# A change to a kernel

A Trainium2 kernel in raw Bass. Each change is traced through the code before it is run; then its result is given, and at the end why.

## The inputs

From the reference program:

~~~python
kernel_name = 'mk_gnn_preln_d1_gnn_r32_a978c8'
~~~

The reference program's inputs, by name, type and shape:

~~~text
x: float32 [3125, 64]
src: int32 [100000]
dst: int32 [100000]
edge_attr_64: float32 [100000, 64]
L0_gnn_enc_node_w: float32 [64, 64]
L0_gnn_enc_node_b: float32 [64]
L0_gnn_enc_edge_w: float32 [64, 64]
L0_gnn_enc_edge_b: float32 [64]
L0_gnn_ln_g: float32 [4, 64]
L0_gnn_ln_b: float32 [4, 64]
L0_gnn_mlp1_w: float32 [4, 64, 128]
L0_gnn_mlp1_b: float32 [4, 128]
L0_gnn_mlp_ln_g: float32 [4, 128]
L0_gnn_mlp_ln_b: float32 [4, 128]
L0_gnn_mlp2_w: float32 [4, 128, 64]
L0_gnn_mlp2_b: float32 [4, 64]
L0_gnn_t: float32 [4]
~~~

## The kernel

This version passes the check below. Parts that the changes do not touch are left out, as marked.

~~~python
import concourse.bass as bass
from concourse import mybir
from contextlib import ExitStack
F32 = mybir.dt.float32
BF16 = mybir.dt.bfloat16
I32 = mybir.dt.int32
U32 = mybir.dt.uint32
ALU = mybir.AluOpType
ACT = mybir.ActivationFunctionType
AX = mybir.AxisListType
N, H, E, L = 3125, 64, 100000, 4
H2 = 2 * H
# ... lines 13 to 15 left out
P = 128
SUB = 4
CH = P * SUB
NCH = 98
HALF = NCH * CH
HALF_AT = E - HALF
# ... lines 22 to 25 left out
NP, NK = 125, 25
# ... lines 27 to 32 left out
ECOLS = E // NP
HB = 10
NHB = ECOLS // HB
assert NHB % 2 == 0 and NHB * HB == ECOLS and NHB <= NCH - 4
SB = 500
NSB = E // SB
# ... lines 39 to 44 stand in the diff
        ctx.enter_context(nc.allow_non_contiguous_dma(reason="columns of parameters"))
        def sb(name, shape, dt=F32):
            return ctx.enter_context(nc.sbuf_tensor(name, shape, dt))
        def pb(name, shape, dt=F32):
            return ctx.enter_context(nc.psum_tensor(name, shape, dt))
        def sem(name):
            return ctx.enter_context(nc.semaphore(name))
# ... lines 52 to 64 stand in the diff
        t_all = sb("t_all", [P, L])
        enc_wb = sb("enc_wb", [H + 1, H])
        w1b = sb("w1b", [H + 1, L, H2])
        w2_all = sb("w2_all", [H2, L, H])
# ... lines 69 to 71 left out
        zero_row = sb("zero_row", [1, 2 * H])
        lng_all = sb("lng_all", [NP, L, H])
        lnb_all = sb("lnb_all", [NP, L, H])
        t_now = sb("t_now", [P, 1])
        w1_now = sb("w1_now", [H + 1, H2])
        w2_now = sb("w2_now", [H2, H])
        g1_now = sb("g1_now", [H2, 1])
# ... lines 79 to 85 stand in the diff
        seam_fall = sb("seam_fall", [H, 1])
# ... lines 87 to 95 stand in the diff
        rex = sb("rex", [P, CH])
        M = two("M", [P, CH + 1])
        S = two("S", [P, CH])
        W = two("W", [P, CH])
        sw_out = two("sw_out", [P, 2, SUB, 2, H])
# ... lines 101 to 123 left out
        fall_sb = sb("fall_sb", [NCH, 2, CH], BF16)
# ... lines 125 to 127 left out
        hi_b = sb("hi_b", [NP, ECOLS], BF16)
        lo_b = sb("lo_b", [NP, ECOLS], BF16)
        count_i = sb("count_i", [NP, NP], I32)
        count_b = sb("count_b", [NP, NP], BF16)
        hot_hi = two("hot_hi", [NP, HB, NP], BF16)
        hot_lo = two("hot_lo", [NP, HB, NK], BF16)
        hist = sb("hist", [NP, NK])
        hist_sum = sb("hist_sum", [NP, 1])
# ... lines 136 to 138 left out
        seam_col = sb("seam_col", [NP, 1])
        seam_row = sb("seam_row", [1, 4])
        seam_dst = sb("seam_dst", [H, 2], I32)
        drops = sb("drops", [NCH, 2, CH])
        drop_col = sb("drop_col", [NCH, 1])
        drop_flag = sb("drop_flag", [1, 1])
        unsorted_i = sb("unsorted_i", [1, 1], I32)
# ... lines 146 to 156 stand in the diff
        row_count = sb("row_count", [NP, 1])
        rank_row = sb("rank_row", [1, SB], I32)
        rank_cols = sb("rank_cols", [NP, ECOLS], I32)
        src_cols = sb("src_cols", [NP, ECOLS], I32)
# ... lines 161 to 164 left out
        zeros_b = sb("zeros_b", [NP, NP], BF16)
# ... lines 166 to 169 left out
        pA = pb("pA", [P, CH])
        pH = pb("pH", [P, CH])
        pX = [pb(f"pX{s}", [P, CH]) for s in range(2)]
        pR = [pb(f"pR{s}", [P, CH]) for s in range(2)]
        pT = [pb(f"pT{s}", [P, CH]) for s in range(2)]
        par_in = sem("par_in")
        dst_in = sem("dst_in")
# ... lines 177 to 183 stand in the diff
        block_in, block_seen, rank_summed, rank_mm, rank_ready, rank_stored, rank_base, rank_base_mm = (
            sem(n) for n in ("block_in", "block_seen", "rank_summed", "rank_mm", "rank_ready", "rank_stored", "rank_base", "rank_base_mm"))
        cols_in, move_in, move_ready, moved, move_free, resorted_in = (
            sem(n) for n in ("cols_in", "move_in", "move_ready", "moved", "move_free", "resorted_in"))
# ... lines 188 to 200 stand in the diff
        m_done = sem("m_done")
        d_done = sem("d_done")
        du_done = sem("du_done")
        ex_done = sem("ex_done")
        rex_done = sem("rex_done")
        sw_done = sem("sw_done")
        back_tp = sem("back_tp")
        back_sb = sem("back_sb")
# ... lines 209 to 223 left out
        sp_passed, pool_passed, pe_passed = (sem(f"{n}_passed") for n in ("sp", "pool", "pe"))
        N_PAR = 2 + 9 + 4 + 2
        def done(turn):
            return turn + (1 + PRE)
        def value(engine, v):
            return v if isinstance(v, int) else engine.snap(v)
        def edge_rows(ap, h, first):
            return ap[bass.ds(first, CH), :].rearrange("(p t) c -> p t c", t=SUB)
        block = ctx.enter_context(nc.Block())
        @block.sync
        def _(sp):
            sp.dma_start(x_in[:, :, :], x.rearrange("(p k) c -> p k c", k=NK)).then_inc(x_loaded, 16)
            def load_windows(table, signal):
                for h in range(2):
                    first = h * HALF_AT
                    sp.dma_start(dst_win[:, h, 1:], table[first:first + HALF].rearrange("(q j) -> q j", j=CH)).then_inc(signal, 16)
# ... lines 240 to 246 stand in the diff
            with sp.If(unsorted != 0):
                sp.sem_inc(rank_stored, 16)
# ... lines 249 to 260 left out
                sp.dma_start(src_cols[:, :], src.rearrange("(p c) -> p c", c=ECOLS)).then_inc(cols_in, 16)
                with sp.Fori(0, ECOLS) as c:
                    sp.wait_ge(move_free, c + 1)
# ... lines 264 to 331 stand in the diff
                q = value(sp, l * (NCH // 2))
                for s in range(2):
                    sp.wait_ge(sw_stored[s], q * 32 + 32 * (NCH // 2 + 1))
                    sp.wait_ge(m_stored[s], q * 16 + 16 * (NCH // 2 + 1))
                sp.sem_inc(sp_passed, 1)
                sp.dma_start(seam_m[:, 1:2], max_cols[:, bass.ds(seam_at, 1)]).then_inc(seam_in, 16)
                seam_row_ap = sw_rows[bass.ds(seam_at + HALF, 1), :].rearrange("o (s c) -> c (o s)", s=2)
                sp.dma_start(seam_sw1[:, :], seam_row_ap).then_inc(seam_in, 16)
                sp.wait_ge(seam_done, l + 1)
                sp.dma_start(sw_rows[bass.ds(seam_at + HALF, 1), :].rearrange("o (s c) -> c (o s)", s=2),
                             seam_sw[:, :]).then_inc(seam_stored, 16)
# ... lines 343 to 371 stand in the diff
            unsorted = pool.value_load(unsorted_i[0:1, 0:1], min_val=0, max_val=1)
            with pool.If(unsorted != 0):
                pool.sem_inc(move_free, 1)
                with pool.Fori(0, ECOLS) as c:
                    pool.wait_ge(move_in, c * 16 + 16)
                    pool.wait_ge(move_ready, c + 1)
                    pool.sem_inc(pool_passed, 1)
                    for table, rows in ((attr_sorted, move_attr), (src_sorted, move_src), (dst_sorted, move_dst)):
                        pool.indirect_dma_start(table, bass.IndirectOffsetOnAxis(move_rank[:, :].bitcast(U32), 0),
# ... lines 381 to 400 stand in the diff
                    for k in range(k0, k0 + w):
# ... lines 402 to 408 stand in the diff
        def _(act):
            for h in range(2):
                rows = slice(h * H, h * H + H)
                act.dma_start(edge_b2[rows, :], edge_b[:, None]).then_inc(par_in, 16)
            act.dma_start(t_all[:, :], t[None, :].to_broadcast([P, L])).then_inc(par_in, 16)
# ... lines 414 to 436 left out
            act.sem_inc(r_done, PRE)
            act.sem_inc(u_done, PRE)
            act.sem_inc(ex_done, PRE)
            act.sem_inc(back_sb, 2 * PRE)
            act.sem_inc(node_t_sb, PRE)
# ... lines 442 to 485 stand in the diff
                def to_sb(j):
                    act.wait_ge(node_tp, done(G0 + j))
                    act.wait_ge(y_mm, done(G0 + (j - 2)))
                    w = GROUPS[j][1]
                    act.activation(node_t[j % 2][0:H, 0:w * NP], (pA, pH)[j % 2][0:H, 0:w * NP], ACT.Copy).then_inc(node_t_sb, 1)
# ... lines 491 to 519 left out
                for j in range(NG + 1):
# ... lines 521 to 524 left out
                    if j + 2 < NG:
# ... lines 526 to 532 stand in the diff
        def _(pe):
            pe.wait_ge(consts, 8)
# ... lines 535 to 555 left out
            with pe.If(unsorted != 0):
                pe.wait_ge(rank_base, 1)
                pe.matmul(pH[0:NP, 0:1], below[:, :], row_count[:, :], start=True, stop=True).then_inc(rank_base_mm, 1)
                with pe.Fori(0, NSB) as b:
                    pe.wait_ge(rank_summed, b + 1)
                    pe.matmul(pT[0][0:1, 0:SB], ones_col[:, :], rank_part[:, :], start=True, stop=True).then_inc(rank_mm, 1)
            pe.sem_inc(attr_tp, PRE)
            pe.sem_inc(x_mm, PRE)
            pe.sem_inc(back_tp, 2 * PRE)
            pe.sem_inc(node_tp, PRE)
# ... lines 566 to 631 stand in the diff
                    pe.wait_ge(agg_done, done(G0 + j))
                    pe.wait_ge(node_t_sb, done(G0 + (j - 2)))
                    pe.sem_inc(pe_passed, 1)
                    for k in range(w):
                        last = pe.transpose((pA, pH)[j % 2][0:H, k * NP:(k + 1) * NP], agg[j % 2][:, k, :], ident[0:NP, 0:NP])
# ... lines 637 to 677 left out
        def _(dve):
# ... lines 679 to 709 left out
            for j, (k0, w) in enumerate(GROUPS):
                dve.wait_ge(enc_mm, j + 1)
                last = v.tensor_copy(z[:, k0:k0 + w, :], pX[j % 2][0:NP, 0:w * H].rearrange("p (k c) -> p k c", c=H))
                last.then_inc(enc_out, 1)
                if j == 0:
                    dve.wait_ge(order_tp, 1)
                    v.tensor_reduce(drop_flag[:, :], pT[0][0:1, 0:NCH], AX.X, ALU.max)
                    dve.drain()
# ... lines 718 to 724 stand in the diff
                v.memset(S[s][:, :], 0.0)
                v.memset(W[s][:, :], 0.0)
            dve.wait_ge(order_known, 1)
            unsorted = dve.value_load(unsorted_i[0:1, 0:1], min_val=0, max_val=1)
            with dve.If(unsorted != 0):
# ... lines 730 to 754 left out
                with dve.Fori(0, NSB) as b:
# ... lines 756 to 772 left out
                    v.tensor_copy(rank_row[:, :], pT[0][0:1, 0:SB]).then_inc(rank_ready, 1)
                dve.wait_ge(cols_in, 48)
                with dve.Fori(0, ECOLS) as c:
                    dve.wait_ge(move_free, c + 1)
# ... lines 777 to 788 stand in the diff
            v.tensor_scalar(seam_fall[:, :], seam_fall[:, :], FAR, None, ALU.mult)
# ... lines 790 to 810 left out
            def layer(l, first_layer=False):
# ... lines 812 to 817 left out
                v.tensor_copy(lng_now[:, :], lng_all[:, one, :].rearrange("p o n -> p (o n)"))
# ... lines 819 to 865 stand in the diff
                    v.tensor_reduce(hist_sum[:, :], hist[:, :], AX.X, ALU.add).then_inc(cum_step, 1)
                    v.memset(scr[:, :], 0.0)
# ... lines 868 to 873 stand in the diff
                    dve.drain()
                    v.tensor_scalar(scr[:, :], cum[:, :], float(HALF_AT), 1e9, ALU.is_le, ALU.mult)
# ... lines 876 to 887 left out
                    v.tensor_tensor(scr[:, :], scr[:, :], has_edges[:, :], ALU.mult)
                    dve.drain()
# ... lines 890 to 908 stand in the diff
                v.tensor_tensor(seam_m[:, 0:1], M[last_s][0:H, CUT_COL + 1:CUT_COL + 2], seam_fall[:, :], ALU.add)
# ... lines 910 to 999 left out
~~~

## The check

Each version is built for the chip and then run in the instruction-level simulator with its race detector on. The run must end, and the outputs must be finite and agree with the reference within bounds. A version can fail by a data race, a semaphore race, a deadlock, NaN or inf, wrong values, a read of memory that it has not written, or a refusal by the build. The simulator fills memory that was never written with NaN and refuses most reads of bytes that still belong to an earlier tile. The race detector takes semaphore waits and drains, with what follows from them, as order. Queue order serves between TensorE's matmuls and transposes, except in the row-tile case below; on another engine it does not order a compute instruction's write after an earlier compute instruction's read, whatever the distance. It also counts as data races, when nothing orders them, two engines on one PSUM bank and 32-partition quadrant, reads included; two matmuls from different row tiles of one tiling mode into one bank and quadrant; and two Pool instructions in which different Q7 cores both read or both write the same 16 partitions, the cores being counted from each operand's start partition. A wait on an engine's compute instruction covers its earlier compute instructions. Most reads of SBUF or PSUM bytes last written under another tensor's name are refused, padding included.

## Change 1, to the kernel above

~~~diff
--- before.py
+++ after.py
@@ -39,6 +39,12 @@
 assert NSB * SB == E
 EMPTY_ROW = 2 * HALF
 PRE = 2
+RING = 7
+USES = NCH // RING
+assert USES * RING == NCH
+AHEAD = RING - 1
+HOT_AT = 2
+assert HOT_AT + NHB + 4 < NCH
 def program(nc, x, src, dst, attr, enc_w, enc_b, edge_w, edge_b, ln_g, ln_b, w1, b1, g1, bb1, w2, b2, t, out):
     ctx = ExitStack()
     with ctx:
@@ -52,13 +58,13 @@
         z_rows = nc.dram_tensor("z_rows", (N, H), F32, kind="Internal").ap()
         sw_rows = nc.dram_tensor("sw_rows", (2 * HALF + 1, 2 * H), F32, kind="Internal").ap()
         max_cols = nc.dram_tensor("max_cols", (H, HALF), F32, kind="Internal").ap()
-        fall_rows = nc.dram_tensor("fall_rows", (2, HALF), BF16, kind="Internal").ap()
+        e_cols = nc.dram_tensor("e_cols", (NCH, P, CH), F32, kind="Internal").ap()
         rank_of = nc.dram_tensor("rank_of", (E,), I32, kind="Internal").ap()
         src_sorted = nc.dram_tensor("src_sorted", (E, 1), I32, kind="Internal").ap()
         dst_sorted = nc.dram_tensor("dst_sorted", (E, 1), I32, kind="Internal").ap()
         attr_sorted = nc.dram_tensor("attr_sorted", (E, H), F32, kind="Internal").ap()
         ident = sb("ident", [P, P])
-        half_sel = sb("half_sel", [2, P], BF16)
+        chunk_sel = sb("chunk_sel", [NCH, NCH], BF16)
         below = sb("below", [NP, NP])
         edge_w2 = sb("edge_w2", [P, P])
         edge_b2 = sb("edge_b2", [P, 1])
@@ -79,7 +85,8 @@
         bb1_now = sb("bb1_now", [H2, 1])
         lng_now = sb("lng_now", [NP, H])
         lnb_now = sb("lnb_now", [NP, H])
-        idx_in = [sb(f"idx_in{s}", [P, 2, SUB], I32) for s in range(2)]
+        src_win = sb("src_win", [NCH, 2, CH], I32)
+        idx_all = sb("idx_all", [P, 2, SUB, NCH], I32)
         row_idx = sb("row_idx", [NP, NK], I32)
         has_edges = sb("has_edges", [NP, NK])
         seam_end = sb("seam_end", [1, 1], I32)
@@ -87,9 +94,9 @@
         def two(name, shape, dt=F32):
             return [sb(f"{name}{s}", shape, dt) for s in range(2)]
         attr_in = two("attr_in", [P, SUB, 2, H])
-        fall_in = two("fall_in", [2, CH], BF16)
-        zsrc = two("zsrc", [P, SUB, 2, H])
-        attr_t = two("attr_t", [P, CH])
+        attr_t = sb("attr_t", [P, CH])
+        e_in = [sb(f"e_in{b}", [P, CH]) for b in range(RING)]
+        zsrc = [sb(f"zsrc{b}", [P, SUB, 2, H]) for b in range(RING)]
         r = two("r", [P, CH])
         du = two("du", [P, 2, CH])
         ex = two("ex", [P, 2, CH])
@@ -146,11 +153,11 @@
         node_i = sb("node_i", [NP, NK], I32)
         node_f = sb("node_f", [NP, NK])
         dst_all = sb("dst_all", [NP, SB], I32)
-        dst_all_f = sb("dst_all_f", [NP, SB])
-        is_node = sb("is_node", [NP, SB])
-        nth = sb("nth", [NP, SB])
-        rank_part = sb("rank_part", [NP, SB])
-        no_add = sb("no_add", [NP, SB])
+        dst_all_f = e_in[0][0:NP, 0:SB]
+        is_node = e_in[1][0:NP, 0:SB]
+        nth = e_in[2][0:NP, 0:SB]
+        rank_part = e_in[3][0:NP, 0:SB]
+        no_add = e_in[4][0:NP, 0:SB]
         ones_col = sb("ones_col", [NP, 1])
         block_count = sb("block_count", [NP, NK])
         next_rank = sb("next_rank", [NP, NK])
@@ -177,7 +184,8 @@
         x_loaded = sem("x_loaded")
         consts = sem("consts")
         dve_consts = sem("dve_consts")
-        fall_ready, fall_stored = sem("fall_ready"), sem("fall_stored")
+        fall_ready, zero_stored = sem("fall_ready"), sem("zero_stored")
+        src_in, src_f_ready, idx_tp, idx_ready = (sem(n) for n in ("src_in", "src_f_ready", "idx_tp", "idx_ready"))
         hot_ready, hot_used, hist_done, cum_step, cum_mm = (sem(n) for n in ("hot_ready", "hot_used", "hist_done", "cum_step", "cum_mm"))
         seam_known = sem("seam_known")
         order_step, order_tp, order_known = sem("order_step"), sem("order_tp"), sem("order_known")
@@ -188,13 +196,16 @@
         enc_in, enc_tp, enc_sb, enc_mm, enc_out = (sem(n) for n in ("enc_in", "enc_tp", "enc_sb", "enc_mm", "enc_out"))
         z_ready, z_stored = sem("z_ready"), sem("z_stored")
         layer_par = sem("layer_par")
-        idx_loaded = [sem(f"idx_loaded{s}") for s in range(2)]
-        loads = [sem(f"loads{s}") for s in range(2)]
-        gathered = [sem(f"gathered{s}") for s in range(2)]
+        attr_loaded = [sem(f"attr_loaded{s}") for s in range(2)]
+        e_loaded = [sem(f"e_loaded{b}") for b in range(RING)]
+        e_stored = [sem(f"e_stored{b}") for b in range(RING)]
+        gathered = [sem(f"gathered{b}") for b in range(RING)]
         m_stored = [sem(f"m_stored{s}") for s in range(2)]
         sw_stored = [sem(f"sw_stored{s}") for s in range(2)]
         attr_tp = sem("attr_tp")
         attr_sb = sem("attr_sb")
+        e_mm = sem("e_mm")
+        e_ready = sem("e_ready")
         x_mm = sem("x_mm")
         r_done = sem("r_done")
         u_done = sem("u_done")
@@ -240,7 +251,11 @@
                     tail = table[first:first + HALF - CH].rearrange("(q j) -> q j", j=CH)
                     sp.dma_start(dst_win[1:NCH, h, 0:1], tail[:, CH - 1:CH]).then_inc(signal, 16)
                 sp.dma_start(seam_dst[:, :], table[HALF_AT - 1:HALF_AT + 1][None, :].to_broadcast([H, 2])).then_inc(signal, 16)
+            def load_src(table, signal):
+                for h in range(2):
+                    sp.dma_start(src_win[:, h, :], table[h * HALF_AT:h * HALF_AT + HALF].rearrange("(q j) -> q j", j=CH)).then_inc(signal, 16)
             load_windows(dst, dst_in)
+            load_src(src, src_in)
             sp.dma_start(dst_cols[:, :], dst.rearrange("(p c) -> p c", c=ECOLS)).then_inc(cols_in, 16)
             sp.wait_ge(order_known, 1)
             unsorted = sp.value_load(unsorted_i[0:1, 0:1], min_val=0, max_val=1)
@@ -264,68 +279,61 @@
                     sp.sem_inc(sp_passed, 1)
                     sp.dma_start(move_attr[:, :], attr.rearrange("(p c) h -> p c h", c=ECOLS)[:, bass.ds(c, 1), :].rearrange("p o h -> p (o h)")).then_inc(move_in, 16)
                 sp.wait_ge(move_free, ECOLS + 1)
+                sp.wait_ge(src_in, 32)
                 load_windows(dst_sorted.rearrange("e o -> (e o)"), resorted_in)
-            def load(first_edge, s):
-                with sp.If(unsorted != 0):
-                    for h in range(2):
-                        sp.dma_start(attr_in[s][:, :, h, :], edge_rows(attr_sorted, h, first_edge + h * HALF_AT)).then_inc(loads[s], 16)
-                with sp.Else():
-                    for h in range(2):
-                        sp.dma_start(attr_in[s][:, :, h, :], edge_rows(attr, h, first_edge + h * HALF_AT)).then_inc(loads[s], 16)
-                sp.dma_start(fall_in[s][:, :], fall_rows[:, bass.ds(first_edge, CH)]).then_inc(loads[s], 16)
-            def load_idx(first_edge, s):
-                def load_from(table):
-                    for h in range(2):
-                        sp.dma_start(idx_in[s][:, h, :], table[bass.ds(first_edge + h * HALF_AT, CH)].rearrange("(p t) -> p t", t=SUB)).then_inc(idx_loaded[s], 16)
-                with sp.If(unsorted != 0):
-                    load_from(src_sorted.rearrange("e o -> (e o)"))
-                with sp.Else():
-                    load_from(src)
-            def store_m(first_edge, s, g):
-                sp.wait_ge(m_done, done(g))
-                sp.sem_inc(sp_passed, 1)
-                sp.dma_start(max_cols[:, bass.ds(first_edge, CH)], M[s][H:P, 1:CH + 1]).then_inc(m_stored[s], 16)
-            def store_sw(first_edge, s, g):
-                sp.wait_ge(back_sb, 2 * g + 2 * (1 + PRE))
-                for h in range(2):
-                    sp.dma_start(edge_rows(sw_rows, h, first_edge + h * HALF).rearrange("p t c -> p (t c)"),
-                                 sw_out[s][:, h, :, :, :].rearrange("p t s c -> p (t s c)")).then_inc(sw_stored[s], 16)
+                load_src(src_sorted.rearrange("e o -> (e o)"), resorted_in)
             for s in range(2):
                 sp.sem_inc(m_stored[s], 16)
                 sp.sem_inc(sw_stored[s], 32)
-                load_idx(s * CH, s)
+            def load_attr(table, c):
+                for h in range(2):
+                    sp.dma_start(attr_in[c % 2][:, :, h, :], edge_rows(table, h, h * HALF_AT + c * CH)).then_inc(attr_loaded[c % 2], 16)
+            def load_e(c):
+                sp.dma_start(e_in[c % RING][:, :], e_cols[c, :, :]).then_inc(e_loaded[c % RING], 16)
+            def store_m(g0, c):
+                sp.wait_ge(m_done, done(g0 + c))
+                sp.dma_start(max_cols[:, c * CH:(c + 1) * CH], M[c % 2][H:P, 1:CH + 1]).then_inc(m_stored[c % 2], 16)
+            def store_sw(g0, c):
+                sp.wait_ge(back_sb, 2 * g0 + 2 * (c + 1 + PRE))
+                for h in range(2):
+                    sp.dma_start(edge_rows(sw_rows, h, c * CH + h * HALF).rearrange("p t c -> p (t c)"),
+                                 sw_out[c % 2][:, h, :, :, :].rearrange("p t s c -> p (t s c)")).then_inc(sw_stored[c % 2], 16)
+            def first_layer(table):
+                for c in range(2):
+                    load_attr(table, c)
+                for c in range(NCH):
+                    if c + 2 < NCH:
+                        sp.wait_ge(attr_tp, done(c))
+                        load_attr(table, c + 2)
+                    sp.wait_ge(e_ready, c + 1)
+                    sp.dma_start(e_cols[c, :, :], e_in[c % RING][:, :]).then_inc(e_stored[c % RING], 16)
+                    if c >= 1:
+                        store_m(0, c - 1)
+                    if c >= 2:
+                        store_sw(0, c - 2)
+                for c in range(AHEAD):
+                    sp.wait_ge(e_stored[c], 16 * USES)
+                    sp.wait_ge(x_mm, done(NCH - RING + c))
+                    load_e(c)
             sp.wait_ge(z_ready, 1)
             sp.dma_start(z_rows.rearrange("(p k) c -> p k c", k=NK), z[:, :, :]).then_inc(z_stored, 16)
-            sp.wait_ge(fall_ready, 1)
-            for h in range(2):
-                sp.dma_start(fall_rows[h, :].rearrange("(q j) -> q j", j=CH), fall_sb[:, h, :]).then_inc(fall_stored, 16)
-            sp.dma_start(sw_rows[EMPTY_ROW:EMPTY_ROW + 1, :], zero_row[:, :]).then_inc(fall_stored, 16)
-            sp.wait_ge(fall_stored, 48)
-            for s in range(2):
-                load(s * CH, s)
-            def layer(l, seam_at):
-                def step(first, g, q, s, load_at=None, sw=True):
-                    at = first + 2 * CH if load_at is None else load_at
-                    sp.wait_ge(gathered[s], q * 128 + 128)
-                    sp.sem_inc(sp_passed, 1)
-                    load_idx(at, s)
-                    sp.wait_ge(attr_tp, done(g))
-                    sp.sem_inc(sp_passed, 1)
-                    load(at, s)
-                    store_m(first, s, g)
-                    if sw:
-                        store_sw(first - 3 * CH, 1 - s, g - 3)
-                g0, q0 = value(sp, l * NCH), value(sp, l * (NCH // 2))
-                for c in range(4):
-                    step(c * CH, g0 + c, q0 + c // 2, c % 2, sw=c >= 3)
-                with sp.Fori(2, NCH // 2 - 1) as i:
-                    first, g, q = sp.snap(i * (2 * CH)), sp.snap(g0 + i * 2), sp.snap(q0 + i)
-                    for s in range(2):
-                        step(first + s * CH, g + s, q, s)
+            sp.dma_start(sw_rows[EMPTY_ROW:EMPTY_ROW + 1, :], zero_row[:, :]).then_inc(zero_stored, 16)
+            with sp.If(unsorted != 0):
+                first_layer(attr_sorted)
+            with sp.Else():
+                first_layer(attr)
+            def next_layer(g0):
+                for c in range(NCH):
+                    sp.wait_ge(x_mm, done(g0 + (c - 1)))
+                    load_e((c + AHEAD) % NCH)
+                    if c >= 1:
+                        store_m(g0, c - 1)
+                    if c >= 2:
+                        store_sw(g0, c - 2)
+            def end_layer(l, g0, seam_at):
+                store_m(g0, NCH - 1)
                 for c in range(NCH - 2, NCH):
-                    step(c * CH, g0 + c, q0 + c // 2, c % 2, load_at=(c % 2) * CH)
-                for c in range(NCH - 3, NCH):
-                    store_sw(c * CH, c % 2, g0 + c)
+                    store_sw(g0, c)
                 if seam_at is None:
                     sp.wait_ge(seam_known, 1)
                     seam_at = sp.value_load(seam_end[0:1, 0:1], min_val=0, max_val=HALF - 1)
@@ -343,29 +351,29 @@
                 sp.wait_ge(z_ready, l + 2)
                 sp.dma_start(z_rows.rearrange("(p k) c -> p k c", k=NK), z[:, :, :]).then_inc(z_stored, 16)
                 return seam_at
-            seam_at = layer(0, None)
+            seam_at = end_layer(0, 0, None)
             with sp.Fori(1, L) as l:
-                layer(l, seam_at)
+                g0 = value(sp, l * NCH)
+                next_layer(g0)
+                end_layer(l, g0, seam_at)
             sp.wait_ge(z_stored, 16 * (L + 1))
             sp.wait_ge(out_ready, 1)
             sp.dma_start(out.rearrange("(p k) c -> p k c", k=NK), x_in[:, :, :]).then_inc(out_stored, 16)
-            for s in range(2):
-                sp.wait_ge(loads[s], 48 * (L * NCH // 2 + 1))
-                sp.wait_ge(idx_loaded[s], 32 * (L * NCH // 2 + 1))
+            for b in range(RING):
+                sp.wait_ge(e_loaded[b], 16 * ((L - 1) * USES + (1 if b < AHEAD else 0)))
             sp.wait_ge(out_stored, 16)
         @block.gpsimd
         def _(pool):
             pool.memset(ident[:, :], 0.0).then_inc(consts, 1)
             pool.memset(below[:, :], 0.0).then_inc(consts, 1)
-            pool.memset(half_sel[:, :], 0.0).then_inc(consts, 1)
+            pool.memset(chunk_sel[:, :], 0.0).then_inc(consts, 1)
             pool.wait_ge(consts, 3)
             pool.affine_select(out=ident[:, :], in_=ident[:, :], compare_op=ALU.not_equal, fill=1.0, base=0,
                                pattern=[[-1, P]], channel_multiplier=1).then_inc(consts, 1)
             pool.affine_select(out=below[:, :], in_=below[:, :], compare_op=ALU.is_ge, fill=1.0, base=0,
                                pattern=[[-1, NP]], channel_multiplier=1).then_inc(consts, 1)
-            pool.affine_select(out=half_sel[:, :].rearrange("p (m c) -> p m c", c=H),
-                               in_=half_sel[:, :].rearrange("p (m c) -> p m c", c=H), compare_op=ALU.not_equal,
-                               fill=1.0, base=0, pattern=[[-1, 2], [0, H]], channel_multiplier=1).then_inc(consts, 1)
+            pool.affine_select(out=chunk_sel[:, :], in_=chunk_sel[:, :], compare_op=ALU.not_equal, fill=1.0, base=0,
+                               pattern=[[-1, NCH]], channel_multiplier=1).then_inc(consts, 1)
             pool.iota(node_i[:, :], pattern=[[1, NK]], base=0, channel_multiplier=NK).then_inc(consts, 1)
             pool.iota(count_i[:, :], pattern=[[1, NP]], base=0, channel_multiplier=0).then_inc(consts, 1)
             pool.wait_ge(order_known, 1)
@@ -381,20 +389,20 @@
                                                 rows[:, :], None).then_inc(moved, 16)
                     pool.wait_ge(moved, c * 48 + 48)
                     pool.sem_inc(move_free, 1)
-            def layer(l):
+            pool.wait_ge(idx_ready, 2)
+            def layer(l, first_layer=False):
                 pool.wait_ge(z_stored, l * 16 + 16)
                 pool.sem_inc(pool_passed, 1)
-                with pool.Fori(0, NCH // 2) as i:
-                    g, q = pool.snap(l * NCH + i * 2), pool.snap(l * (NCH // 2) + i)
-                    for s in range(2):
-                        pool.wait_ge(x_mm, done(g + (s - 2)))
-                        pool.wait_ge(idx_loaded[s], q * 32 + 32)
+                g0 = value(pool, l * NCH)
+                for c in range(NCH):
+                    if c >= RING or not first_layer:
+                        pool.wait_ge(x_mm, done(g0 + (c - RING)))
                         pool.sem_inc(pool_passed, 1)
-                        for h in range(2):
-                            for t4 in range(SUB):
-                                pool.indirect_dma_start(
-                                    zsrc[s][:, t4, h, :], None, z_rows,
-                                    bass.IndirectOffsetOnAxis(idx_in[s][:, h, t4:t4 + 1].bitcast(U32), 0)).then_inc(gathered[s], 16)
+                    for h in range(2):
+                        for t4 in range(SUB):
+                            pool.indirect_dma_start(
+                                zsrc[c % RING][:, t4, h, :], None, z_rows,
+                                bass.IndirectOffsetOnAxis(idx_all[:, h, t4, c:c + 1].bitcast(U32), 0)).then_inc(gathered[c % RING], 16)
                 pool.wait_ge(seam_stored, l * 16 + 16)
                 pool.sem_inc(pool_passed, 1)
                 for j, (k0, w) in enumerate(GROUPS):
@@ -402,7 +410,7 @@
                         pool.indirect_dma_start(
                             node_sw[:, k, :, :].rearrange("p s c -> p (s c)"), None, sw_rows,
                             bass.IndirectOffsetOnAxis(row_idx[:, k:k + 1].bitcast(U32), 0)).then_inc(node_in[j], 16)
-            layer(0)
+            layer(0, first_layer=True)
             with pool.Fori(1, L) as l:
                 layer(l)
         @block.scalar
@@ -442,44 +450,46 @@
             act.sem_inc(sd1_done, PRE)
             act.sem_inc(hid_done, PRE)
             act.sem_inc(sd2_done, PRE)
-            def layer(l):
+            def layer(l, first_layer=False):
                 act.wait_ge(layer_par, l + 1)
-                def messages(s, g):
-                    act.wait_ge(attr_tp, done(g))
-                    act.activation(attr_t[s][:, :], pA[:, :], ACT.Copy).then_inc(attr_sb, 1)
-                    act.wait_ge(x_mm, done(g))
-                    act.wait_ge(rex_done, done(g - 2))
-                    act.activation(r[s][:, :], pX[s][:, :], ACT.Relu, bias=edge_b2[:, :]).then_inc(r_done, 1)
-                    act.wait_ge(r_done, done(g))
+                g0, q0 = value(act, l * NCH), value(act, l * (NCH // 2))
+                def attr_to_sb(c):
+                    act.wait_ge(attr_tp, done(c))
+                    act.activation(attr_t[:, :], pA[:, :], ACT.Copy).then_inc(attr_sb, 1)
+                def edge_embedding(c):
+                    act.wait_ge(e_mm, c + 1)
+                    if c >= RING:
+                        act.wait_ge(e_stored[c % RING], 16 * (c // RING))
+                    act.activation(e_in[c % RING][:, :], pA[:, :], ACT.Identity, bias=edge_b2[:, :]).then_inc(e_ready, 1)
+                def messages(c):
+                    s = c % 2
+                    act.wait_ge(x_mm, done(g0 + c))
+                    act.wait_ge(rex_done, done(g0 + (c - 2)))
+                    act.activation(r[s][:, :], pX[s][:, :], ACT.Relu).then_inc(r_done, 1)
+                    act.wait_ge(r_done, done(g0 + c))
                     act.activation(du[s][:, 1, :], r[s][:, :], ACT.Copy, scale=t_now[:, 0:1]).then_inc(u_done, 1)
-                def exps(s, g):
-                    act.wait_ge(du_done, done(g))
-                    act.activation(ex[s][:, :, :], du[s][:, :, :], ACT.Exp).then_inc(ex_done, 1)
-                def copy_out(s, g, q):
-                    act.wait_ge(sw_stored[s], q * 32 + 32)
+                def exps(c):
+                    act.wait_ge(du_done, done(g0 + c))
+                    act.activation(ex[c % 2][:, :, :], du[c % 2][:, :, :], ACT.Exp).then_inc(ex_done, 1)
+                def copy_out(c):
+                    act.wait_ge(sw_stored[c % 2], q0 * 32 + (c // 2 + 1) * 32)
                     for b in range(2):
-                        act.wait_ge(back_tp, 2 * g + (2 * PRE + b + 1))
-                        act.activation(sw_out[s][:, :, 2 * b:2 * b + 2, :, :].rearrange("p h t s c -> p (t s) h c"),
+                        act.wait_ge(back_tp, 2 * g0 + 2 * c + (2 * PRE + b + 1))
+                        act.activation(sw_out[c % 2][:, :, 2 * b:2 * b + 2, :, :].rearrange("p h t s c -> p (t s) h c"),
                                        pT[b][:, :].rearrange("p (a h c) -> p a h c", a=4, h=2), ACT.Copy).then_inc(back_sb, 1)
-                def step(c, g, q, a=True, e=True, o=True):
-                    if a:
-                        messages((c + 1) % 2, g + (c + 1))
-                    if o:
-                        copy_out(c % 2, g + (c - 2), q + (c - 2) // 2)
-                    if e:
-                        exps(c % 2, g + c)
-                g0, q0 = value(act, l * NCH), value(act, l * (NCH // 2))
-                step(-1, g0, q0, e=False, o=False)
-                for c in range(2):
-                    step(c, g0, q0, o=False)
-                with act.Fori(1, NCH // 2 - 1) as i:
-                    g, q = act.snap(g0 + i * 2), act.snap(q0 + i)
-                    for c in range(2):
-                        step(c, g, q)
-                step(NCH - 2, g0, q0)
-                step(NCH - 1, g0, q0, a=False)
-                step(NCH, g0, q0, a=False, e=False)
-                step(NCH + 1, g0, q0, a=False, e=False)
+                if first_layer:
+                    attr_to_sb(0)
+                    edge_embedding(0)
+                for c in range(NCH):
+                    messages(c)
+                    if first_layer and c + 1 < NCH:
+                        attr_to_sb(c + 1)
+                    if c >= 1:
+                        copy_out(c - 1)
+                    if first_layer and c + 1 < NCH:
+                        edge_embedding(c + 1)
+                    exps(c)
+                copy_out(NCH - 1)
                 act.wait_ge(seam_max, l + 1)
                 act.activation(seam_e[:, :], seam_m[:, :], ACT.Exp).then_inc(seam_exp, 1)
                 G0 = value(act, l * NG)
@@ -526,7 +536,7 @@
                         to_sb(j + 2)
                     if j >= 1:
                         deviation2(j - 1)
-            layer(0)
+            layer(0, first_layer=True)
             with act.Fori(1, L) as l:
                 layer(l)
         @block.tensor
@@ -566,66 +576,90 @@
             pe.sem_inc(y_mm, PRE)
             pe.sem_inc(hat_tp, PRE)
             pe.sem_inc(o_mm, PRE)
+            pe.wait_ge(src_f_ready, 1)
+            for h in range(2):
+                for t4 in range(SUB):
+                    last = pe.transpose(pR[h][:, t4 * NCH:(t4 + 1) * NCH], drops[:, h, t4:CH:SUB], ident[0:NCH, 0:NCH])
+                last.then_inc(idx_tp, 1)
             def layer(l, first_layer=False):
+                g0 = value(pe, l * NCH)
                 pe.wait_ge(z_ready, l + 1)
-                def front(s, g, q):
-                    pe.wait_ge(loads[s], q * 48 + 48)
-                    pe.wait_ge(d_done, done(g - 2))
-                    pe.matmul(pR[s][:, :], half_sel[:, :], fall_in[s][:, :], start=True, stop=True)
+                if first_layer:
+                    pe.wait_ge(fall_ready, 1)
+                    pe.wait_ge(idx_ready, 2)
+                def attr_to_channels(c):
+                    pe.wait_ge(attr_loaded[c % 2], 32 * (c // 2 + 1))
+                    if c >= 1:
+                        pe.wait_ge(e_ready, c)
                     for t4 in range(SUB):
-                        last = pe.transpose(pA[:, t4:CH:SUB], attr_in[s][:, t4, :, :].rearrange("p h c -> p (h c)"), ident[:, :])
+                        last = pe.transpose(pA[:, t4:CH:SUB], attr_in[c % 2][:, t4, :, :].rearrange("p h c -> p (h c)"), ident[:, :])
                     last.then_inc(attr_tp, 1)
-                    pe.wait_ge(attr_sb, done(g))
-                    pe.matmul(pX[s][:, :], edge_w2[:, :], attr_t[s][:, :], start=True, stop=False, skip_group_check=True)
-                    pe.wait_ge(gathered[s], q * 128 + 128)
+                def edge_linear(c):
+                    pe.wait_ge(attr_sb, done(c))
+                    pe.matmul(pA[:, :], edge_w2[:, :], attr_t[:, :], start=True, stop=True).then_inc(e_mm, 1)
+                def falls(c):
+                    pe.wait_ge(d_done, done(g0 + (c - 2)))
+                    for h in range(2):
+                        pe.matmul(pR[c % 2][h * H:(h + 1) * H, :], chunk_sel[:, c:c + 1].to_broadcast([NCH, H]), fall_sb[:, h, :],
+                                  start=True, stop=True)
+                def add_edges(c):
+                    if first_layer:
+                        pe.wait_ge(e_ready, c + 1)
+                    else:
+                        pe.wait_ge(e_loaded[c % RING], value(pe, (l - 1) * (16 * USES)) + 16 * (c // RING + 1))
+                    pe.wait_ge(r_done, done(g0 + (c - 2)))
+                    pe.matmul(pX[c % 2][:, :], ident[:, :], e_in[c % RING][:, :], start=True, stop=False, skip_group_check=True)
+                def add_nodes(c):
+                    pe.wait_ge(gathered[c % RING], value(pe, l * (128 * USES)) + 128 * (c // RING + 1))
                     for t4 in range(SUB):
-                        last = pe.matmul(pX[s][:, t4:CH:SUB], zsrc[s][:, t4, :, :].rearrange("p h c -> p (h c)"), ident[:, :],
+                        last = pe.matmul(pX[c % 2][:, t4:CH:SUB], zsrc[c % RING][:, t4, :, :].rearrange("p h c -> p (h c)"), ident[:, :],
                                          start=False, stop=(t4 == SUB - 1), skip_group_check=True)
                     last.then_inc(x_mm, 1)
-                def back(s, g):
-                    pe.wait_ge(sw_done, done(g))
+                def back(c):
+                    pe.wait_ge(sw_done, done(g0 + c))
                     for b in range(2):
-                        pe.wait_ge(back_sb, 2 * g + (2 * PRE + b - 1))
+                        pe.wait_ge(back_sb, 2 * g0 + 2 * c + (2 * PRE + b - 1))
                         for t4 in range(2 * b, 2 * b + 2):
                             for n, scanned in enumerate((S, W)):
                                 at = ((t4 % 2) * 2 + n) * P
-                                last = pe.transpose(pT[b][:, at:at + P], scanned[s][:, t4:CH:SUB], ident[:, :])
+                                last = pe.transpose(pT[b][:, at:at + P], scanned[c % 2][:, t4:CH:SUB], ident[:, :])
                         last.then_inc(back_tp, 1)
-                def step(c, g, q, a=True, o=True):
-                    if a:
-                        front((c + 1) % 2, g + (c + 1), q + (c + 1) // 2)
-                    if o:
-                        back(c % 2, g + (c - 2))
-                g0, q0 = value(pe, l * NCH), value(pe, l * (NCH // 2))
-                for c in range(-1, 2):
-                    step(c, g0, q0, o=False)
-                i0 = 1
+                hist_mm = dict(skip_group_check=True)
+                def count_nodes(n):
+                    pe.wait_ge(hot_ready, n + 1)
+                    for col in range(HB):
+                        last = pe.matmul(pH[0:NP, 0:NK], hot_hi[n % 2][:, col, :], hot_lo[n % 2][:, col, :],
+                                         start=False, stop=False, **hist_mm)
+                    last.then_inc(hot_used, 1)
                 if first_layer:
-                    hist_mm = dict(skip_group_check=True)
+                    attr_to_channels(0)
+                    edge_linear(0)
                     pe.matmul(pH[0:NP, 0:NK], zeros_b[:, :], zeros_b[:, 0:NK], start=True, stop=False, **hist_mm)
-                    i0 += NHB // 2
-                    with pe.Fori(1, i0) as i:
-                        g, q = pe.snap(g0 + i * 2), pe.snap(q0 + i)
-                        for c in range(2):
-                            step(c, g, q)
-                            pe.wait_ge(hot_ready, i * 2 + (c - 1))
-                            for col in range(HB):
-                                last = pe.matmul(pH[0:NP, 0:NK], hot_hi[c][:, col, :], hot_lo[c][:, col, :],
-                                                 start=False, stop=False, **hist_mm)
-                            last.then_inc(hot_used, 1)
-                    pe.matmul(pH[0:NP, 0:NK], zeros_b[:, :], zeros_b[:, 0:NK], start=False, stop=True,
-                              **hist_mm).then_inc(hist_done, 1)
-                    pe.wait_ge(cum_step, 1)
-                    pe.matmul(pH[0:NP, 64:65], below[:, :], hist_sum[:, :], start=True, stop=True).then_inc(cum_mm, 1)
-                    pe.wait_ge(cum_step, 2)
-                    pe.transpose(pH[0:1, 128:128 + NP], seam_col[:, :], ident[0:NP, 0:NP]).then_inc(cum_mm, 1)
-                with pe.Fori(i0, NCH // 2 - 1) as i:
-                    g, q = pe.snap(g0 + i * 2), pe.snap(q0 + i)
-                    for c in range(2):
-                        step(c, g, q)
-                step(NCH - 2, g0, q0)
-                for c in range(NCH - 1, NCH + 2):
-                    step(c, g0, q0, a=False)
+                falls(0)
+                add_edges(0)
+                for c in range(NCH):
+                    add_nodes(c)
+                    if first_layer and c + 1 < NCH:
+                        attr_to_channels(c + 1)
+                    if c >= 1:
+                        back(c - 1)
+                    if first_layer and c + 1 < NCH:
+                        edge_linear(c + 1)
+                    if first_layer and 0 <= c - 1 - HOT_AT < NHB:
+                        count_nodes(c - 1 - HOT_AT)
+                    if first_layer and c - 1 - HOT_AT == NHB:
+                        pe.matmul(pH[0:NP, 0:NK], zeros_b[:, :], zeros_b[:, 0:NK], start=False, stop=True,
+                                  **hist_mm).then_inc(hist_done, 1)
+                    if first_layer and c - 1 - HOT_AT == NHB + 1:
+                        pe.wait_ge(cum_step, 1)
+                        pe.matmul(pH[0:NP, 64:65], below[:, :], hist_sum[:, :], start=True, stop=True).then_inc(cum_mm, 1)
+                    if first_layer and c - 1 - HOT_AT == NHB + 2:
+                        pe.wait_ge(cum_step, 2)
+                        pe.transpose(pH[0:1, 128:128 + NP], seam_col[:, :], ident[0:NP, 0:NP]).then_inc(cum_mm, 1)
+                    if c + 1 < NCH:
+                        falls(c + 1)
+                        add_edges(c + 1)
+                back(NCH - 1)
                 G0 = value(pe, l * NG)
                 def to_channels(j):
                     k0, w = GROUPS[j]
@@ -718,7 +752,6 @@
                     v.tensor_copy(unsorted_i[:, :], drop_flag[:, :]).then_inc(order_known, 1)
             dve.wait_ge(enc_out, NG)
             dve.sem_inc(z_ready, 1)
-            dve.sem_inc(hot_used, PRE)
             v.memset(hres[:, :, :], 0.0)
             for s in range(2):
                 v.memset(M[s][:, :], 0.0)
@@ -777,12 +810,17 @@
                     for to, table in ((move_rank, rank_cols), (move_src, src_cols), (move_dst, dst_cols)):
                         v.tensor_copy(to[:, :], table[:, bass.ds(c, 1)])
                     dve.drain().then_inc(move_ready, 1)
-                dve.wait_ge(resorted_in, 16 * 5)
+                dve.wait_ge(resorted_in, 16 * 7)
             with dve.Else():
                 dve.wait_ge(cols_in, 16)
+            dve.wait_ge(src_in, 32)
+            v.tensor_copy(drops[:, :, :], src_win[:, :, :]).then_inc(src_f_ready, 1)
             for h in range(2):
                 v.tensor_tensor(dst_d[:, h, :], dst_win[:, h, 1:], dst_win[:, h, 0:CH], ALU.not_equal)
             dve.drain()
+            for h in range(2):
+                dve.wait_ge(idx_tp, h + 1)
+                v.tensor_copy(idx_all[:, h, :, :], pR[h][:, 0:SUB * NCH].rearrange("p (t q) -> p t q", q=NCH)).then_inc(idx_ready, 1)
             v.tensor_scalar(fall_sb[:, :, :], dst_d[:, :, :], FAR, None, ALU.mult).then_inc(fall_ready, 1)
             v.tensor_tensor(seam_fall[:, :], seam_dst[:, 0:1], seam_dst[:, 1:2], ALU.not_equal)
             dve.drain()
@@ -819,47 +857,36 @@
                 v.tensor_copy(lnb_now[:, :], lnb_all[:, one, :].rearrange("p o n -> p (o n)"))
                 dve.drain().then_inc(layer_par, 1)
                 v.tensor_tensor(hres[:, :, :], hres[:, :, :], b2_all[:, one, :].to_broadcast([NP, NK, H]), ALU.add)
-                def step(c, g, q, b=True, d=True):
+                g0, q0 = value(dve, l * NCH), value(dve, l * (NCH // 2))
+                def running_max(c):
                     s, s1 = c % 2, (c - 1) % 2
-                    g_b, g_d = g + c, g + (c - 1)
-                    if b:
-                        dve.wait_ge(u_done, done(g_b))
-                        dve.wait_ge(m_stored[s], (q + c // 2) * 16 + 16)
-                        v.tensor_tensor_scan(M[s][:, 1:CH + 1], pR[s][:, :], du[s][:, 1, :], M[s1][:, CH:CH + 1], ALU.add, ALU.max)
-                        v.tensor_copy(M[s][:, 0:1], M[s1][:, CH:CH + 1]).then_inc(m_done, 1)
-                    if d:
-                        dve.wait_ge(ex_done, done(g_d))
-                        dve.wait_ge(sw_done, done(g_d - 1))
-                        v.tensor_tensor(rex[:, :], r[s1][:, :], ex[s1][:, 1, :], ALU.mult).then_inc(rex_done, 1)
-                    if b:
-                        dve.wait_ge(m_done, done(g_b))
-                        v.tensor_tensor(du[s][:, 0, :], pR[s][:, :], M[s][:, 0:CH], ALU.add).then_inc(d_done, 1)
-                    if d:
-                        dve.wait_ge(back_tp, 2 * g_d + (2 * PRE - 2))
-                        v.tensor_tensor_scan(S[s1][:, :], ex[s1][:, 0, :], ex[s1][:, 1, :], S[s][:, CH - 1:CH], ALU.mult, ALU.add)
-                    if b:
-                        dve.wait_ge(d_done, done(g_b))
-                        v.tensor_tensor(du[s][:, :, :], du[s][:, :, :], M[s][:, None, 1:CH + 1].to_broadcast([P, 2, CH]),
-                                        ALU.subtract).then_inc(du_done, 1)
-                    if d:
-                        dve.wait_ge(rex_done, done(g_d))
-                        v.tensor_tensor_scan(W[s1][:, :], ex[s1][:, 0, :], rex[:, :], W[s][:, CH - 1:CH], ALU.mult, ALU.add).then_inc(sw_done, 1)
-                g0, q0 = value(dve, l * NCH), value(dve, l * (NCH // 2))
-                step(0, g0, q0, d=False)
-                step(1, g0, q0)
-                i0 = 1
-                if first_layer:
-                    i0 += NHB // 2
-                    with dve.Fori(1, i0) as i:
-                        g, q = dve.snap(g0 + i * 2), dve.snap(q0 + i)
-                        for c in range(2):
-                            step(c, g, q)
-                            dve.wait_ge(hot_used, done(i * 2 + (c - 4)))
-                            cols = bass.ds(i * (2 * HB) + (c - 2) * HB, HB)
-                            v.tensor_tensor(hot_hi[c][:, :, :], count_b[:, None, 0:NP].to_broadcast([NP, HB, NP]),
-                                            hi_b[:, cols][:, :, None].to_broadcast([NP, HB, NP]), ALU.is_equal)
-                            v.tensor_tensor(hot_lo[c][:, :, :], count_b[:, None, 0:NK].to_broadcast([NP, HB, NK]),
-                                            lo_b[:, cols][:, :, None].to_broadcast([NP, HB, NK]), ALU.is_equal).then_inc(hot_ready, 1)
+                    dve.wait_ge(u_done, done(g0 + c))
+                    dve.wait_ge(m_stored[s], q0 * 16 + (c // 2 + 1) * 16)
+                    v.tensor_tensor_scan(M[s][:, 1:CH + 1], pR[s][:, :], du[s][:, 1, :], M[s1][:, CH:CH + 1], ALU.add, ALU.max)
+                    v.tensor_copy(M[s][:, 0:1], M[s1][:, CH:CH + 1]).then_inc(m_done, 1)
+                    dve.wait_ge(m_done, done(g0 + c))
+                    v.tensor_tensor(du[s][:, 0, :], pR[s][:, :], M[s][:, 0:CH], ALU.add).then_inc(d_done, 1)
+                    dve.wait_ge(d_done, done(g0 + c))
+                    v.tensor_tensor(du[s][:, :, :], du[s][:, :, :], M[s][:, None, 1:CH + 1].to_broadcast([P, 2, CH]),
+                                    ALU.subtract).then_inc(du_done, 1)
+                def running_sums(c):
+                    s, s1 = c % 2, (c - 1) % 2
+                    dve.wait_ge(ex_done, done(g0 + c))
+                    dve.wait_ge(sw_done, done(g0 + (c - 1)))
+                    v.tensor_tensor(rex[:, :], r[s][:, :], ex[s][:, 1, :], ALU.mult).then_inc(rex_done, 1)
+                    dve.wait_ge(back_tp, 2 * g0 + 2 * c + (2 * PRE - 2))
+                    v.tensor_tensor_scan(S[s][:, :], ex[s][:, 0, :], ex[s][:, 1, :], S[s1][:, CH - 1:CH], ALU.mult, ALU.add)
+                    dve.wait_ge(rex_done, done(g0 + c))
+                    v.tensor_tensor_scan(W[s][:, :], ex[s][:, 0, :], rex[:, :], W[s1][:, CH - 1:CH], ALU.mult, ALU.add).then_inc(sw_done, 1)
+                def node_one_hots(n):
+                    if n >= 2:
+                        dve.wait_ge(hot_used, n - 1)
+                    cols = slice(n * HB, (n + 1) * HB)
+                    v.tensor_tensor(hot_hi[n % 2][:, :, :], count_b[:, None, 0:NP].to_broadcast([NP, HB, NP]),
+                                    hi_b[:, cols][:, :, None].to_broadcast([NP, HB, NP]), ALU.is_equal)
+                    v.tensor_tensor(hot_lo[n % 2][:, :, :], count_b[:, None, 0:NK].to_broadcast([NP, HB, NK]),
+                                    lo_b[:, cols][:, :, None].to_broadcast([NP, HB, NK]), ALU.is_equal).then_inc(hot_ready, 1)
+                def node_ends_1():
                     dve.wait_ge(hist_done, 1)
                     v.tensor_copy(hist[:, :], pH[0:NP, 0:NK])
                     dve.drain()
@@ -868,6 +895,7 @@
                     dve.drain()
                     v.tensor_tensor_scan(cum[:, :], hist[:, :], scr[:, :], 0.0, ALU.add, ALU.add)
                     v.tensor_scalar(has_edges[:, :], hist[:, :], 0.0, None, ALU.is_gt)
+                def node_ends_2():
                     dve.wait_ge(cum_mm, 1)
                     dve.drain()
                     v.tensor_scalar(cum[:, :], cum[:, :], pH[0:NP, 64:65], None, ALU.add)
@@ -890,19 +918,24 @@
                     v.tensor_scalar(scr[:, :], scr[:, :], float(EMPTY_ROW), None, ALU.add)
                     dve.drain()
                     v.tensor_copy(row_idx[:, :], scr[:, :])
+                def node_ends_3():
                     dve.wait_ge(cum_mm, 2)
                     v.tensor_reduce(seam_row[:, 0:1], pH[0:1, 128:128 + NP], AX.X, ALU.min)
                     dve.drain()
                     v.tensor_scalar(seam_row[:, 1:2], seam_row[:, 0:1], -float(1 + HALF_AT), None, ALU.add)
                     dve.drain()
                     v.tensor_copy(seam_end[:, :], seam_row[:, 1:2]).then_inc(seam_known, 1)
-                with dve.Fori(i0, NCH // 2 - 1) as i:
-                    g, q = dve.snap(g0 + i * 2), dve.snap(q0 + i)
-                    for c in range(2):
-                        step(c, g, q)
-                step(NCH - 2, g0, q0)
-                step(NCH - 1, g0, q0)
-                step(NCH, g0, q0, b=False)
+                for c in range(NCH):
+                    running_max(c)
+                    running_sums(c)
+                    if first_layer and 0 <= c - HOT_AT < NHB:
+                        node_one_hots(c - HOT_AT)
+                    if first_layer and c - HOT_AT == NHB + 1:
+                        node_ends_1()
+                    if first_layer and c - HOT_AT == NHB + 2:
+                        node_ends_2()
+                    if first_layer and c - HOT_AT == NHB + 3:
+                        node_ends_3()
                 last_s = (NCH - 1) % 2
                 dve.wait_ge(sw_done, g0 + (NCH + PRE))
                 dve.wait_ge(seam_in, l * 32 + 32)
~~~

### Trace

1. Hunks in order.
   - Constants RING=7, USES=14, AHEAD=6, HOT_AT=2.
   - DRAM `fall_rows` becomes `e_cols`. `half_sel` becomes `chunk_sel` [98,98].
   - `idx_in` becomes `src_win` plus `idx_all`. `e_in` and `zsrc` become 7-slot rings, and `attr_t` is single. Five rank buffers become views of `e_in[0..4]`.
   - Semaphores: `zero_stored`, `src_in`, `src_f_ready`, `idx_tp`, `idx_ready`, `attr_loaded`, `e_loaded`, `e_stored`, `e_mm`, `e_ready`; `gathered` per slot.
   - SP: source windows, unrolled first layer with `e_cols` stores, later layers that load `e_in`.
   - Pool: constants, unrolled gathers.
   - ACT: edge embedding split out, messages without bias.
   - PE: index transposes, falls from `fall_sb`, edge and node sums, histogram placement.
   - DVE: index copy, reordered steps, node ends in three parts.

2. Is the index table right? `drops[:, h, t4:CH:SUB]` is [98,128], and its transpose [128,98] goes to columns t4*98 of `pR[h]`; four of them take 392 of 512 fp32. Element (p,q) is src[h*49824+512q+4p+t4], which matches `edge_rows` "(p t)". Values below 3125 are exact in fp32. PE waits `src_f_ready` 1, DVE waits `idx_tp` h+1, and Pool and PE wait `idx_ready` 2 before gathers and falls. In the unsorted branch the counts are 4+1 windows plus 2, or 7*16, matching `dve.wait_ge(resorted_in, 16 * 7)`. The first `src_win` load is waited for before the second. Closed.

3. Falls: stationary `chunk_sel[:, c:c+1]` broadcast to [98,64] and moving `fall_sb[:, h, :]` [98,512] pick row c of the half into partitions 64h..64h+63. Both are bf16 in SBUF, one bank out, outputs starting at 0 and 64, same row range. Pool constants total 3+3+2 = 8, as `pe.wait_ge(consts, 8)` asks. `fall_ready` is waited for, and `d_done` for c-2 guards the overwrite.

4. Do the views of `e_in[0..4]` clash with the ring? The rank work ends before DVE posts `src_f_ready`. PE waits for that, and ACT writes `e_in` only after `e_mm`, which follows. The tensor name is the same, so the name rule is not hit.

5. Layer 0, pA: transposes for c+1 wait `e_ready` c+1, hence ACT has read chunk c. `edge_linear(c+1)` waits `attr_sb`, so ACT has read the transposes. `attr_t` is rewritten after `e_mm` for the previous chunk.

6. Deadlock walk.
   - c=0: ACT does attr 0, embedding 0, messages 0, attr 1, embedding 1, exps 0. PE does nodes 0, attr 1, linear 1, falls 1, edges 1, of which attr 1, linear 1 and edges 1 are fed by ACT.
   - c=1: `back(0)` needs `sw_done` 3, given after exps 0. `copy_out(0)` then runs, and SP stores it in its iteration 2.
   - c=50: SP's `store_sw(48)` needs ACT's `copy_out(48)`, done in ACT iteration 49, before anything that needs SP iteration 51.
   - Histogram: DVE one-hots at c=n+2, PE at n+3; the last is n=79 at c=82. `hist_done` is at PE c=83, where `back(82)` needs only DVE sums 82, which precede `node_ends_1` at 83. `cum_mm` 1 and 2 come at 84 and 85. No cycle.

7. DVE and ACT same-engine reuse. M[s] at c was read by the subtract at c-2. `u_done` for c follows ACT's wait on `rex_done` for c-2, which DVE posts after that subtract. `ex[s]` is rewritten after `du_done` for c, later in DVE order than W at c-2. `rex` waits `sw_done` c-1. All closed by these waits.

8. Gather ring: slot c%7 is refilled after `x_mm` for c-7. Counts per layer are 14*128 = 1792, and PE's bases agree.

9. Load counts of `e_in`: six loads after layer 0, then layer 1 step c loads (c+6)%98 into slot (c+6)%7 after `x_mm` for c-1, the slot's last matmul reader. Slot 0 in layer 1 at c=0 needs 16 and has its preload. The final waits are 42+1 for b<6 and 42 for slot 6. Consistent.

10. Who else reads the slots? The layer-0 store does: `sp.dma_start(e_cols[c, :, :], e_in[c % RING][:, :]).then_inc(e_stored[c % RING], 16)`. Slot 6 serves c=6,13,...,97, fourteen stores, final value 224. ACT's `act.wait_ge(e_stored[c % RING], 16 * (c // RING))` reaches 16*13 = 208 at c=97, covering chunk 90's store only. SP's tail is `for c in range(AHEAD): sp.wait_ge(e_stored[c], 16 * USES)`, slots 0 to 5. Nothing waits `e_stored[6]` to 224.

11. Consequence: layer 1, c=0 runs `load_e(6)`, writing `e_in[6]` after only `x_mm`. The store of chunk 97, which reads `e_in[6]`, has no completion wait. Later `load_e(97)` reads `e_cols[97]`, again without one. Could the shared SP queue order them? By the Trainium skill's DMA page, completion is not FIFO per issuing engine, and placing a dependent DMA on the same queue does not replace a semaphore wait. The waits on `sw_stored` and `m_stored` between them belong to other DMAs, so queue placement does not close this pair.

12. `zero_stored` is incremented by the EMPTY_ROW store and appears in no wait; the removed block had `sp.wait_ge(fall_stored, 48)`. Pool's `sw_rows` gather waits `seam_stored` only. A gather that counts as touching EMPTY_ROW has no wait on that write's own semaphore either. Whether any node is empty is not shown, so this is second in certainty.

13. Space: the growth is about +17.6 KB per partition; the total cannot be formed from the printed lines.

14. Weighing: values and counts look right and no cycle was found. Two DMA completions lost their waits. The zero row is met first, at the end of layer 0, if the gather counts as reading it. The slot-6 pair at the start of layer 1 has statically overlapping bytes and is the surer one. Both are data races, and the remaining doubt is how the detector treats DMAs on one queue. The forecast is a data race.

Verdict before the run: it fails with a data race (chance of passing: 27 in 100).

### Result

The version failed with a semaphore race.

~~~text
SemaphoreRace: The program ends on core 0 but no engine of the core is ordered after these semaphore increments. Wait for each on core 0 before the program ends (a plain Pool drain also waits for Pool's own DMAs):
  semaphore $106 zero_stored: SP (I-147) (incremented it to 16)
~~~

## Trying a fix

Step 12 found it: the EMPTY_ROW store (SP I-147) raises `zero_stored` to 16, and no wait replaces the removed `fall_stored` one. A wait on SP orders it before the seam store that Pool awaits. Steps 10 and 11 show the same slip: `e_stored[6]` lacks its wait for 224.

~~~diff
--- before.py
+++ after.py
@@ -312,4 +312,5 @@
                     if c >= 2:
                         store_sw(0, c - 2)
+                sp.wait_ge(e_stored[AHEAD], 16 * USES)
                 for c in range(AHEAD):
                     sp.wait_ge(e_stored[c], 16 * USES)
@@ -323,4 +324,5 @@
             with sp.Else():
                 first_layer(attr)
+            sp.wait_ge(zero_stored, 16)
             def next_layer(g0):
                 for c in range(NCH):
~~~

SP now passes `zero_stored` 16 before the seam store, so Pool's wait on `seam_stored` orders its gathers after the zero row. Slot 6 gets fourteen stores, exactly 224, all issued before the new wait, so neither wait can deadlock. No memory is added. What remains is a fault that the first report hid, for instance wrong values; the write of `zero_row`, in left-out lines, is now ordered only by `z_ready`. A pass is more likely than not. Chance of passing: 80 in 100.

The patched version passed the check.

The run confirms the patched version, which was not run on a chip. The `zero_stored` wait cures the named fault, and Pool could hold it before its `node_sw` gathers instead. "The same slip" is unproven: the failing run names `zero_stored` alone. The `e_stored[AHEAD]` wait, not tested alone, may be more order than needed. "ordered only by `z_ready`" guesses at left-out lines, and SP passes `order_known` earlier too.

## Why change 1 failed

The deciding rule comes from the message: some engine must be ordered after every DMA's increment before the program ends. Before the change `sp.wait_ge(fall_stored, 48)` counted the zero-row store together with the two stores to `fall_rows`.

For a chip, the Trainium skill's DMA page says that a DMA reading what an earlier DMA wrote needs a wait on the earlier one's semaphore. Harm on a chip is not shown here: whether any node is empty is not printed, and full counts on later stores through the same engines may already cover the zero-row store, as said below for chunk 97.

The trace in hindsight. Step 12 found the line and said that `zero_stored` "appears in no wait", but took it only as a data race with the gather and ranked it second. It assumed that the fault needs a reader. The check lists a semaphore race among its failures, and a DMA's increment which no engine is ordered after is one; that needs no empty node and no timing. A list of new semaphores against their waits would have pointed to a semaphore race.

Steps 10, 11 and 14 put `e_stored[6]` first. The count holds: fourteen stores reach 224, and the largest wait in the failing version is 208. The failing run did not report it, and the patched version adds a wait for it, so no run shows that this wait is needed.

Step 11 set aside the waits on `sw_stored` and `m_stored` too quickly. By the Trainium skill's DMA page a DMA's semaphore write lands after every earlier write from the same engine. A full count on a later store that uses the same engines can therefore cover the store of chunk 97. Whether the detector reasons this way is not shown. Step 11 also treated both accesses alike. Within one ring a later packet's write comes after an earlier packet's read, so where `load_e(6)` and the store of chunk 97 put the same bytes on the same ring, queue order does serve the overwrite of `e_in[6]`. It does not serve the later read of `e_cols[97]`.

To carry over. When a change removes a wait shared by several DMAs or moves one of them to a new semaphore, check that some wait, direct or through what follows from it, orders an engine after every `then_inc` on a new name before the program ends. Check also that whatever reads the bytes the DMA wrote, or overwrites the bytes it read, is ordered after it. A DMA's increment that no engine is ordered after before the program ends is a semaphore race in this check, with or without a reader.
